# A change to a kernel

A Trainium2 kernel in raw Bass. Each change is traced through the code before it is run; then its result is given, and at the end why.

## The inputs

From the reference program:

~~~python
kernel_name = 'mk_vit_tower_d2_tok_img768_r4_7344de'
~~~

The reference program's inputs, by name, type and shape:

~~~text
x: float32 [4, 96, 96, 3]
L0_tok_W0: float32 [192, 192]
L0_tok_b0: float32 [192]
L0_tok_W1: float32 [768, 192]
L0_tok_b1: float32 [192]
L0_tok_W2: float32 [3072, 192]
L0_tok_b2: float32 [192]
L0_attn_W_real: float32 [8, 192, 32]
L0_attn_W_imag: float32 [8, 192, 32]
L0_attn_pw1: float32 [8, 16, 192]
L0_attn_pb1: float32 [8, 16]
L0_attn_pw2: float32 [8, 16]
L0_attn_pb2: float32 [8]
L0_attn_m_real: float32 [8, 64, 32]
L0_attn_m_imag: float32 [8, 64, 32]
L0_attn_values: float32 [8, 64, 192]
L0_attn_gate_w: float32 [8, 1536]
L0_attn_gate_b: float32 [8]
L0_attn_out_w: float32 [192, 192]
L0_attn_out_b: float32 [192]
L0_attn_beta: float32 []
L0_attn_P_real: float32 [32, 32]
L0_attn_P_imag: float32 [32, 32]
L0_attn_C_real: float32 [32, 32]
L0_attn_C_imag: float32 [32, 32]
L0_attn_enc_r_w: float32 [32, 192]
L0_attn_enc_i_w: float32 [32, 192]
L0_attn_r_out_w: float32 [192, 64]
L0_attn_r_out_b: float32 [192]
L0_attn_ew1: float32 [3, 192, 192]
L0_attn_eb1: float32 [3, 192]
L0_attn_eg: float32 [3, 192]
L0_attn_ebt: float32 [3, 192]
L0_attn_ew2: float32 [3, 192, 192]
L0_attn_eb2: float32 [3, 192]
L0_attn_rw1: float32 [16, 192]
L0_attn_rb1: float32 [16]
L0_attn_rw2: float32 [3, 16]
L0_attn_rb2: float32 [3]
L0_ffn_router_w: float32 [192, 7]
L0_ffn_routing_bias: float32 [7]
L0_ffn_sw_gate: float32 [192, 384]
L0_ffn_sw_up: float32 [192, 384]
L0_ffn_sw_down: float32 [384, 192]
L0_ffn_rw_gate: float32 [7, 192, 384]
L0_ffn_rw_up: float32 [7, 192, 384]
L0_ffn_rw_down: float32 [7, 384, 192]
L1_attn_in_proj_weight: float32 [576, 192]
L1_attn_in_proj_bias: float32 [576]
L1_attn_logit_scale: float32 [12, 1, 1]
L1_attn_head_scale: float32 [12, 1, 1]
L1_attn_out_w: float32 [192, 192]
L1_attn_out_b: float32 [192]
L1_ffn_ln1_w: float32 [192]
L1_ffn_ln2_w: float32 [192]
L1_ffn_c_attn_w: float32 [576, 192]
L1_ffn_c_proj_w: float32 [192, 192]
L1_ffn_w_g: float32 [8, 192]
L1_ffn_c_fc: float32 [8, 192, 768]
L1_ffn_c_proj_e: float32 [8, 768, 192]
~~~

## The kernel

This version passes the check below. Parts that the changes do not touch are left out, as marked.

~~~python
from contextlib import ExitStack
import concourse.bass as bass
from concourse import mybir
F32 = mybir.dt.float32
F32R = mybir.dt.float32r
BF16 = mybir.dt.bfloat16
ACT = mybir.ActivationFunctionType
ALU = mybir.AluOpType
X = mybir.AxisListType.X
B, IMG, C, D = 4, 96, 3, 192
SIDES = (8, 16, 32)
PATCHES = [(IMG // s) ** 2 for s in SIDES]
N = sum(PATCHES)
T = B * N
HALF = T // 2
TT = 126
NT = T // TT
DH = D // 2
# ... lines 19 to 30 left out
QT = 95
K1 = N - 128
KT = N + K1
BANKS = 8
BANK = 512
EPS = 1e-5
NEG = -1.0e30
class Ring:
    def __init__(self, bank_full, emptied):
        self.bank_full, self.emptied = bank_full, emptied
        self.n = 0
        self.count = {k: 0 for k in emptied}
        self.at = {}
        self.order = []
        self.skipped, self.ahead = 0, {}
        self.loops, self.bodies, self.before = {}, {}, {}
    def add(self, fills, times=1):
        first, base = self.n, dict(self.count)
        for key, eng in fills:
            self.count[eng] += 1
            self.at[key] = [self.n, eng, self.count[eng], len(fills) if times > 1 else 0, 0]
            self.ahead[key] = self.skipped
            self.order.append(key)
            self.n += 1
        if times > 1:
            assert len(fills) % BANKS == 0
            for z, (key, eng) in enumerate(fills):
                self.loops[key], self.bodies[key], self.before[key] = z, [f[0] for f in fills], base
                self.at[key][4] = self.count[eng] - base[eng]
            for eng in self.count:
                self.count[eng] += (times - 1) * (self.count[eng] - base[eng])
            self.n = first + times * len(fills)
            self.order += [fills[j][0] for j in range(len(fills))] * (times - 1)
# ... lines 64 to 68 left out
    def bank(self, key):
        return self.at[key][0] % BANKS
    def full(self, key, i=0, back=0):
        pos, _, _, stride, _ = self.at[key]
        pos -= back * stride + self.ahead[key]
        return self.bank_full, i * stride + (pos + 1) if stride else pos + 1
    def done(self, key, i=0, back=0):
        _, eng, nth, length, stride = self.at[key]
        nth -= back * stride
        assert nth > 0
        return self.emptied[eng], i * stride + nth if length else nth
    def free(self, key, i=0):
        pos, _, _, length, _ = self.at[key]
        if pos < BANKS:
            return None
        if length:
            offset = self.loops[key]
            body = self.bodies[key]
            if offset >= BANKS:
                return self.done(body[offset - BANKS], i)
            return self.done(body[offset - BANKS], i, back=1)
        pos -= BANKS
        while self.order[pos] is None:
            pos -= BANKS
        before = self.order[pos]
        own, inside = self.at[before][0], self.at[before][3]
        return self.done(before, (pos - own) // inside if inside else 0)
    def all_done(self, key):
        return [(self.emptied[e], n) for e, n in self.before[key].items() if n]
def vit_tower(nc, a, out):
    with ExitStack() as ctx:
        def sb(name, shape, dt=F32):
            return ctx.enter_context(nc.sbuf_tensor(name, shape, dt))
        def sem(name):
            return ctx.enter_context(nc.semaphore(name))
        banks = ctx.enter_context(nc.psum_tensor("bank", [128, BANKS * BANK], F32))
        psum = [banks[:, i * BANK:(i + 1) * BANK] for i in range(BANKS)]
        bank_full, emptied_v, emptied_s = sem("bank_full"), sem("emptied_v"), sem("emptied_s")
        ring = Ring(bank_full, {"v": emptied_v, "s": emptied_s})
        v_step = sem("v_step")
        ALL_LOADS = {}
        def loaded(name):
            if name not in ALL_LOADS:
                ALL_LOADS[name] = sem("ld_" + name)
            return ALL_LOADS[name], 16 * LOADS[name]
# ... lines 114 to 122 left out
        gT = big4[0:DH + 1, :].rearrange("p (c t) -> p c t", c=6)
# ... lines 124 to 131 left out
        xT = sb("xT", [DH + 1, 2, T])
        bn = sb("bn", [TT, 18, 6]); mv = sb("mv", [TT, 18, 2]); rstd = sb("rstd", [TT, 18])
# ... lines 134 to 145 left out
        half = sb("half", [TT, 2 * NT]); drop = sb("drop", [TT, 2 * NT])
# ... lines 147 to 159 left out
        pw2 = sb("pw2", [128, 8]); pb2 = sb("pb2", [TT, 8]); hones = sb("hones", [128, 2])
# ... lines 161 to 164 left out
        vp = sb("vp", [128, 4, D]); gm = sb("gm", [128, 4, 8])
# ... lines 166 to 168 left out
        prT = big1[:, :].rearrange("p (j t) -> p j t", j=4)
        big2 = sb("big2", [128, 4 * T])
        sqT = big2[:, :].rearrange("p (j t) -> p j t", j=4)
        pn = sb("pn", [TT, NT, 16]); pp = sb("pp", [TT, NT, 8]); pa = sb("pa", [TT, NT, 8]); rr = sb("rr", [TT, NT, 8])
# ... lines 173 to 177 left out
        x1 = big3[0:TT, :].rearrange("p (t n) -> p t n", t=NT)
        gts = sb("gts", [TT, NT, 8]); red = sb("red", [TT, NT]); gsum = sb("gsum", [TT, NT])
        h1 = sb("h1", [TT, NT, D]); h2 = sb("h2", [TT, NT, D])
# ... lines 181 to 187 stand in the diff
        rg = sb("rg", [TT, NT, 3])
        egb = sb("egb", [DH, 6, 2])
        h2T = h1T
        aT = big1[:, 0:3 * T].rearrange("p (m t) -> p m t", m=3)
# ... lines 192 to 201 left out
        over, before = (mt[0:TT, z * 64:(z + 1) * 64].rearrange("p (a b) -> p a b", a=8) for z in range(2))
# ... lines 203 to 207 left out
        LP = [(TT, 0), (TT, 0), (128, N - 64)]
# ... lines 209 to 238 left out
        zT, qT0, qsq, uu = (big4[0:r, z * T:(z + 1) * T] for z, r in enumerate((128, 64, 64, 128)))
# ... lines 240 to 245 left out
        LOADS = dict(route=3, qkv=4, l1=4, wq2=2, caus=5, moe=7, mask=2, tok7=1, const=5, tok8=3, tok16=2, t32=2, t32b=1, t32c=1, t32d=1, m=3, val=3, wp=4, small=6, b0=7, enc=3, ew1=2, ew2=3)
# ... lines 247 to 251 left out
        ring.add([(("h0", t), "v") for t in range(NT)])
        ring.add([("g", "v")])
# ... lines 254 to 262 stand in the diff
        ring.add([(("agT", t), "s") for t in range(NT)])
# ... lines 264 to 278 stand in the diff
        ring.add([("rt", "v")])
        pair = lambda u, m: [(("sg", u, m), "s"), (("su", u, m), "v")]
# ... lines 281 to 334 left out
        w_up = [sem(f"w_up{s}") for s in range(3)]; w_down = [sem(f"w_down{s}") for s in range(4)]
        sel1_r = sem("sel1_r"); oh1_r = sem("oh1_r"); eid_r = sem("eid_r"); row1_r = sem("row1_r"); oh1c_r = sem("oh1c_r")
        z1_set = sem("z1_set"); yd1_z = sem("yd1_z"); xd1_w = sem("xd1_w"); sca1 = sem("sca1")
        gat1 = [sem(f"gat1_{j}") for j in range(NJ)]; y1_in = [sem(f"y1_in{u}") for u in range(2)]
        m_fc = [sem(f"m_fc{s}") for s in range(2)]; m_pj = [sem(f"m_pj{s}") for s in range(2)]
        rsig_in = sem("rsig_in"); rsig = sem("rsig"); ssum_r = sem("ssum_r"); snorm = sem("snorm")
        lexp_in = sem("lexp_in"); lexp = sem("lexp"); lsexp_in = sem("lsexp_in"); lsexp = sem("lsexp"); o_ready = sem("o_ready")
        v_set = sem("v_set"); v_zero = sem("v_zero"); mlg = sem("mlg"); mexp = sem("mexp")
        sel_r = sem("sel_r"); oh_r = sem("oh_r")
        xd_w = sem("xd_w"); yd_z = sem("yd_z"); z_set = sem("z_set"); row_r = sem("row_r")
        gat = [sem(f"gat{z}") for z in range(NS)]; y_r = sem("y_r"); sca = sem("sca")
        y_in = [sem(f"y_in{u}") for u in range(2)]; y6_in = [sem(f"y6_in{u}") for u in range(2)]; sca6 = sem("sca6"); oh7_r = sem("oh7_r"); oh0_r = sem("oh0_r")
        xn_ready = sem("xn_ready")
        var_ready = sem("var_ready")
        std_ready = sem("std_ready")
        prep = sem("prep")
        sq_ready = sem("sq_ready")
# ... lines 352 to 358 stand in the diff
            def load(name, *pairs):
                s, n = loaded(name)
                assert len(pairs) * 16 == n, name
                for dst, src in pairs:
# ... lines 363 to 456 left out
        def _(te):
            def take(key, i=0):
                w = ring.free(key, i)
                if w:
                    te.wait_ge(*w)
                return psum[ring.bank(key)]
            def acc(o, pairs, first=True, last=True):
                for k, (l, r) in enumerate(pairs):
                    mm = te.matmul(o, l, r, start=first and k == 0, stop=last and k == len(pairs) - 1)
                return mm
            def spin(ps, n):
                for _ in range(n):
                    te.matmul(ps[:, 0:128], ident[:, :], ident[:, :], start=True, stop=True)
            def tr_pairs(name, src, xn_base, idle=0, groups=range(NT // 2)):
                for g in groups:
# ... lines 472 to 474 left out
                    for q in range(2):
                        t = 2 * g + q
                        te.wait_ge(xn_ready, xn_base + t + 1)
                        for k in range(2):
                            c0 = k * 252 + q * TT
# ... lines 480 to 517 left out
            te.wait_ge(*loaded("val"))
            for c in range(4):
                ps = take(("vp", c))
                acc(ps[:, 0:D], [(valT[:, k, c * 128:(c + 1) * 128], owT[:, k, :]) for k in range(2)])
                acc(ps[:, D:D + 16], [(valT[:, k, c * 128:(c + 1) * 128], gwT[:, k, c, :]) for k in range(2)]).then_inc(bank_full, 1)
            tr_pairs("ln0", xn, 0)
            te.wait_ge(*loaded("wp"))
            te.wait_ge(*ring.done(("ln0", 2)))
# ... lines 526 to 545 stand in the diff
                pq = [take(("ov", t, q)) for q in range(2)]
                for z in range(4):
                    for q in range(2):
                        r = slice(64 * q, 64 * q + 64)
                        mm = te.matmul(pq[q][0:TT, z * 128:(z + 1) * 128].rearrange("p (f s) -> p f s", f=2),
# ... lines 551 to 556 stand in the diff
                    te.wait_ge(vrow, 1)
# ... lines 558 to 577 stand in the diff
                    spin(ps, 5)
# ... lines 579 to 582 left out
            for t in range(NT):
                ps = take(("h1", t))
                te.wait_ge(*ring.done(("agT", t)))
                acc(ps[0:TT, 0:D], [(prT[:, j, t * TT:(t + 1) * TT], vp[:, j, :]) for j in range(4)]).then_inc(bank_full, 1)
            for g in range(NT // 2):
                ps = take(("h1T", g))
                for q in range(2):
                    t = 2 * g + q
                    te.wait_ge(*ring.done(("h1", t)))
                    for k in range(2):
                        c0 = k * 252 + q * TT
                        mm = te.transpose(ps[0:DH, c0:c0 + TT], h1[:, t, k * DH:(k + 1) * DH], ident[0:TT, 0:TT])
# ... lines 595 to 603 stand in the diff
            for t in range(NT):
# ... lines 605 to 608 left out
            for u in range(2):
# ... lines 610 to 623 stand in the diff
                ps = take(("rs", t))
                te.matmul(ps[0:TT, 0:D], uu[:, t * TT:(t + 1) * TT], roW[:, :], start=True, stop=True).then_inc(bank_full, 1)
            for g in range(NT // 2):
                ps = take(("h2T", g))
                if g == 0:
                    spin(ps, 10)
                for q in range(2):
                    t = 2 * g + q
                    te.wait_ge(*ring.done(("rs", t)))
                    for k in range(2):
                        c0 = k * 252 + q * TT
                        mm = te.transpose(ps[0:DH, c0:c0 + TT], h2[:, t, k * DH:(k + 1) * DH], ident[0:TT, 0:TT])
                mm.then_inc(bank_full, 1)
            te.wait_ge(*ring.done(("h2T", 2)))
# ... lines 638 to 651 stand in the diff
                    n0, n1 = (0, 384) if q == 0 else (384, 576)
# ... lines 653 to 666 stand in the diff
                te.wait_ge(*ring.done(("e1T", t // 3, 5)))
                for q in range(2):
                    ps = take(("y", t, q))
                    for z in range(2 - q):
                        e = 2 * q + z
                        mm = acc(ps[0:TT, z * D:(z + 1) * D],
                                 [(gT[0:kr(c), c, t * TT:(t + 1) * TT], ew2[0:kr(c), c, :]) for c in (2 * e, 2 * e + 1)])
                    mm.then_inc(bank_full, 1)
            tr_pairs("ln1", xn, NT, 16)
            te.wait_ge(*loaded("route"))
# ... lines 677 to 681 left out
            te.wait_ge(*loaded("moe"))
# ... lines 683 to 755 left out
            for r in range(3):
                for l in range(4):
                    ps = take(("qk", r, l))
                    for z in range(2) if r == 2 else (r,):
                        p, n0 = (64, 64 * z) if r == 2 else (TT, 0)
                        c0 = l * N + LP[r][1]
# ... lines 762 to 860 left out
            def y_columns(i):
                ps = take(("yb", i))
                for z in range(2):
                    te.wait_ge(*ring.done(("yt", i, z)))
                    for k in range(2):
                        c0 = k * N + z * (N - QT)
# ... lines 867 to 938 left out
            def first(e):
# ... lines 940 to 972 left out
        def _(ac):
            def full(key, i=0):
                ac.wait_ge(*ring.full(key, i))
                return psum[ring.bank(key)]
            def quad(key):
                c0 = ring.bank(key) * BANK
# ... lines 979 to 986 left out
            for u in range(2):
                for m in range(2):
                    ps = full(("emb", u, m))
                    ac.activation(byimg[m][:, 2 * u:2 * u + 2, 0:144], ps[0:DH, 0:288].rearrange("p (i n) -> p i n", i=2),
                                  ACT.Identity, bias=tokb[:, m, 0:1]).then_inc(emptied_s, 1)
            for m in range(2):
                ps = full(("e16", m))
                ac.activation(byimg[m][:, :, 144:180], ps[0:DH, 0:144].rearrange("p (i n) -> p i n", i=B),
                              ACT.Identity, bias=tokb[:, m, 1:2]).then_inc(emptied_s, 1)
            ps = full("norms")
            ac.activation(mi[:, 0:256], ps[:, 0:256], ACT.Sqrt)
            ac.activation(mi[0:64, 256:320], ps[0:64, 256:320], ACT.Sqrt).then_inc(emptied_s, 1)
            ps = full("e32")
            ac.activation(e32[:, :], ps[0:36, 0:D], ACT.Copy).then_inc(emptied_s, 1)
# ... lines 1001 to 1004 left out
            it.then_inc(emptied_s, 1)
            ac.wait_ge(var_ready, 1)
            ac.activation(rstd[:, 0:NT], rstd[:, 0:NT], ACT.Sqrt).then_inc(std_ready, 1)
            evac_pairs("ln0", xT)
            ac.wait_ge(*loaded("wp"))
# ... lines 1010 to 1024 stand in the diff
                    if t >= 2 and q == 0:
                        ac.wait_ge(ovr, t - 1)
                    ac.activation(ov2[:, t % 2, q:8:2, :], ps[0:TT, :].rearrange("p (a n) -> p a n", a=4),
                                  ACT.Square).then_inc(emptied_s, 1)
            for u in range(2):
                ps = full(("vb", u))
                ac.activation(vB[0:TT, u * HALF:(u + 1) * HALF], ps[0:TT, 0:HALF], ACT.Copy).then_inc(emptied_s, 1)
# ... lines 1032 to 1038 stand in the diff
            for t in range(NT):
                ps = full(("agT", t))
                ac.activation(prT[:, :, t * TT:(t + 1) * TT], ps[:, 0:504].rearrange("p (j t) -> p j t", j=4), ACT.Copy).then_inc(emptied_s, 1)
            evac_pairs("h1T", h1T)
            for u in range(2):
                cs = slice(u * HALF, (u + 1) * HALF)
# ... lines 1045 to 1053 stand in the diff
                ac.wait_ge(nm, t + 1)
                if t >= 2:
# ... lines 1056 to 1080 stand in the diff
            evac_pairs("ln1", xT)
            ac.wait_ge(rsig_in, 1)
            ac.activation(pv[:, :, 0:7], pv[:, :, 0:7], ACT.Sigmoid).then_inc(rsig, 1)
            for z in range(6):
# ... lines 1085 to 1087 left out
                ac.activation(sgS[:, z % 2, :], ps[:, 0:HALF], ACT.Silu).then_inc(emptied_s, 1)
            def tile_rows_in(j):
                ps = full(("tx", j))
                ac.activation(xe1[:, j % 2, :, :], ps[0:DH, 0:2 * TS].rearrange("p (k c) -> p k c", k=2), ACT.Copy).then_inc(emptied_s, 1)
            def tile_gate(j):
# ... lines 1093 to 1095 left out
                ac.activation(sg1[:, j % 2, :], ps[:, 0:FI], ACT.Silu).then_inc(emptied_s, 1)
# ... lines 1097 to 1190 left out
        def _(ve):
            n_step = [0]
            def st(inst):
                inst.then_inc(v_step, 1)
                n_step[0] += 1
            def own():
                ve.wait_ge(v_step, n_step[0])
            def full(key, i=0):
                ve.wait_ge(*ring.full(key, i))
                return psum[ring.bank(key)]
            def quad(key):
                c0 = ring.bank(key) * BANK
# ... lines 1203 to 1247 left out
            for t in range(NT):
                ps = full(("h0", t))
                ve.tensor_copy(h[:, t, :], ps[0:TT, 0:D]).then_inc(emptied_v, 1)
# ... lines 1251 to 1253 left out
            ve.tensor_copy(gsb[:, :], ps[0:64, 0:64]).then_inc(emptied_v, 1)
# ... lines 1255 to 1268 left out
            for c in range(4):
                ps = full(("vp", c))
# ... lines 1271 to 1295 stand in the diff
            own()
            ve.tensor_copy(vrep[:, :, :], bc(vtok[:, :], [TT, NT, TT])).then_inc(vrow, 1)
            for t in range(NT):
                av = att[:, t, :].rearrange("p (a s) -> p a s", a=8)
                ve.wait_ge(*ring.done(("ov", t, 1)))
# ... lines 1301 to 1306 stand in the diff
            st(ve.scalar_tensor_tensor(rr[:, :, :], pp[:, :, :], float(S0S) / S0D, rr[:, :, :], ALU.mult, ALU.add))
            own()
            st(ve.tensor_scalar(rr[:, :, :], rr[:, :, :], 1e-8, None, ALU.add))
            own()
            st(ve.reciprocal(rr[:, :, :], rr[:, :, :]))
            own()
            st(ve.tensor_tensor(pn[:, :, 0:8], pa[:, :, :], rr[:, :, :], ALU.mult))
            st(ve.scalar_tensor_tensor(pn[:, :, 8:16], pp[:, :, :], 1.0 / S0D, rr[:, :, :], ALU.mult, ALU.mult))
            own()
            for t in range(NT):
# ... lines 1317 to 1319 left out
                ve.tensor_tensor(av, av, bc(pn[:, t, 8:16], [TT, 8, 64]), ALU.add).then_inc(att_w, 1)
            ve.wait_ge(*loaded("l1"))
            ve.tensor_scalar(lsc[:, :, :], lsc[:, :, :], 4.605170185988092, None, ALU.min).then_inc(lsexp_in, 1)
            ps = full("gl")
            ve.tensor_tensor(gts[:, :, :], ps[0:TT, 0:48].rearrange("p (t n) -> p t n", t=NT),
                             gateb[:, :].unsqueeze(1).to_broadcast([TT, NT, 8]), ALU.add).then_inc(emptied_v, 1)
            ve.wait_ge(*ring.done("gl"))
            st(ve.tensor_reduce(red[:, :], gts[:, :, :], X, ALU.max))
            own()
            ve.tensor_tensor(gts[:, :, :], gts[:, :, :], bc(red[:, :], [TT, NT, 8]), ALU.subtract).then_inc(plog, 1)
# ... lines 1330 to 1338 left out
                ve.tensor_tensor(av, av, bc(gts[:, t, :], [TT, 8, 64]), ALU.mult).then_inc(att_g, 1)
            for t in range(NT):
# ... lines 1341 to 1355 stand in the diff
                n = HALF if t % 3 == 1 else N
                c0 = (t // 3) * HALF + (0 if t % 3 < 2 else N)
                ve.wait_ge(*ring.done(("S", t)))
                ve.tensor_tensor_reduce(ex[:, t % 2, 0:n], ex[:, t % 2, 0:n], vB[0:TT, c0:c0 + n], 1.0, 0.0,
                                        ALU.mult, ALU.add, nei[:, t:t + 1]).then_inc(e_used, 1)
            ve.wait_ge(*ring.done(("vb", 1)))
            for t in range(NT):
                n = HALF if t % 3 == 1 else N
                c0 = (t // 3) * HALF + (0 if t % 3 < 2 else N)
                ps = full(("S", t))
                st(ve.tensor_reduce(red[:, t:t + 1], ps[0:TT, 0:n], X, ALU.max))
                own()
                ve.tensor_scalar(nmax[:, t:t + 1], red[:, t:t + 1], -SQ, None, ALU.mult).then_inc(nm, 1)
# ... lines 1369 to 1374 stand in the diff
            st(ve.tensor_tensor(nei[:, :], nei[:, :], esum[:, :], ALU.mult))
            own()
            ve.wait_ge(bsig, 1)
# ... lines 1378 to 1387 left out
            st(ve.tensor_tensor(sc1[:, :], sc2[:, :], nq[:, :], ALU.mult))
            for t in range(NT):
                st(ve.scalar_tensor_tensor(h2[:, t, :], rob[:, :], sc2[:, t:t + 1], h1[:, t, :], ALU.mult, ALU.add))
            own()
# ... lines 1392 to 1398 stand in the diff
            ve.wait_ge(*ring.done("rl"))
# ... lines 1400 to 1428 stand in the diff
                    ps = full(("y", t, e // 2))
                    own()
                    it = ve.scalar_tensor_tensor(h[:, t, :], ps[0:TT, (e % 2) * D:(e % 2 + 1) * D], rg[:, t, e:e + 1], h[:, t, :],
# ... lines 1432 to 1434 left out
                    else:
                        it.then_inc(emptied_v, 1)
# ... lines 1437 to 1578 left out
            def squares(r):
                p = LP[r][0]
                ve.tensor_reduce(ssum2[0:p, r, :, :], sqk[r][0:p, :, :].rearrange("p l (a d) -> p l a d", d=AD), X, ALU.add).then_inc(ssum_r, 1)
# ... lines 1582 to 1657 left out
            r1, r2, var = rstd[:, 0:NT], rstd[:, NT:2 * NT], mv[:, 0:NT, 1]
# ... lines 1659 to 1830 left out
            for what, e in ORDER:
                if what == "xt":
                    rows_in(e)
                elif what == "pj":
                    rows_out(e)
                    if e == ME - 2:
                        ve.wait_ge(hb, 2 * NT)
# ... lines 1838 to 1852 left out
        def _(po):
            po.wait_ge(*loaded("b0"))
            po.wait_ge(*ring.full(("ln0", 2)))
            for t in range(NT):
                po.tensor_tensor(xn[:, t, :], xn[:, t, :], outb[:, :], ALU.add).then_inc(xob, 1)
# ... lines 1858 to 1863 stand in the diff
            po.wait_ge(yd1_z, 16)
            po.wait_ge(xd1_w, 32)
            po.wait_ge(row1_r, 1)
            for j in range(NJ):
                po.indirect_dma_start(xg1[:, j, :], None, xd1[:, :], bass.IndirectOffsetOnAxis(row1[:, j:j + 1], 0),
                                      bounds_check=2 * T - 1, oob_is_err=False).then_inc(gat1[j], 16)
            for j in range(NJ - 2):
                po.wait_ge(*ring.done(("td", j)))
                po.indirect_dma_start(yd1[:, :], bass.IndirectOffsetOnAxis(row1[:, j:j + 1], 0), yo1[:, j, :], None,
                                      bounds_check=2 * T - 1, oob_is_err=False).then_inc(sca1, 16)
            for i in range(B):
                po.wait_ge(*ring.full(("oT", i // 2, 1)))
                po.memset(v32[i], 0.0).then_inc(v_zero, 1)
            po.wait_ge(o_ready, 12)
            for s in range(2):
                po.memset(nmx[s], 0.0)
            po.wait_ge(v_zero, B)
            for i in range(B):
                po.memset(v32[i][:, :, :, AD], 1.0)
            po.tensor_scalar(nid, ident[0:QT, 0:QT], -1.0, None, ALU.mult).then_inc(v_set, 1)
            po.wait_ge(*ring.full(("q2", 0, 0)))
            po.memset(zero, 0.0).then_inc(z_set, 1)
# ... lines 1886 to 1905 left out
def lay_out(x, n):
    import numpy as np
    a = {}
    def put(name, v):
        v = np.ascontiguousarray(v)
        a[name] = v.astype(np.float32) if v.dtype == np.float64 else v
# ... lines 1912 to 1930 left out
    pr, pi, cr, ci = (l0(k).T for k in ("P_real", "P_imag", "C_real", "C_imag"))
# ... lines 1932 to 1937 left out
    pw2 = np.zeros((8, 16, 8), np.float32)
# ... lines 1939 to 1944 left out
    put("pb2", l0("pb2")); put("gateb", l0("gate_b")); put("outb", l0("out_b")); put("beta", l0("beta").reshape(1))
    put("rob", l0("r_out_b")); put("rb2", l0("rb2"))
    put("encT", rows(np.concatenate([l0("enc_r_w"), l0("enc_i_w")]).T, DH))
    wr, wi = l0("r_out_w").T[:32], l0("r_out_w").T[32:]
# ... lines 1949 to 1955 stand in the diff
    put("ew2", rows(l0("ew2").transpose(0, 2, 1).reshape(576, D), DH)); put("eb2", l0("eb2").reshape(1, 3, D))
    f = lambda k: n["L0_ffn_" + k]
    put("rwt", rows(f("router_w"), DH)); put("rbias", f("routing_bias"))
    put("tri8", (np.arange(8)[None, :] < np.arange(8)[:, None]).astype(np.float32).reshape(64))
# ... lines 1960 to 2007 left out
~~~

## The check

Each version is built for the chip and then run in the instruction-level simulator with its race detector on. The run must end, and the outputs must be finite and agree with the reference within bounds. A version can fail by a data race, a semaphore race, a deadlock, NaN or inf, wrong values, a read of memory that it has not written, or a refusal by the build. The simulator fills memory that was never written with NaN and refuses most reads of bytes that still belong to an earlier tile.

## Change 1, to the kernel above

~~~diff
--- before.py
+++ after.py
@@ -181,7 +181,7 @@
         h1T = sb("h1T", [DH + 1, 2, T])
         encT = sb("encT", [DH, 2, 64])
         roW = sb("roW", [128, D]); rob = sb("rob", [TT, D]); ones = sb("ones", [128, 1]); sg4 = sb("sg4", [128, 1])
-        imgL = sb("imgL", [2, TT]); imgR = sb("imgR", [2, HALF])
+        imgL = sb("imgL", [2, TT], BF16); imgR = sb("imgR", [2, HALF], BF16)
         nmax = sb("nmax", [TT, NT]); esum = sb("esum", [TT, NT]); ex = sb("ex", [TT, 2, HALF]); nei = sb("nei", [TT, NT])
         sc1 = sb("sc1", [TT, NT]); sc2 = sb("sc2", [TT, NT]); nq = sb("nq", [TT, NT])
         rw1 = sb("rw1", [DH + 1, 2, 16]); r1T = sb("r1T", [16, T]); rw2 = sb("rw2", [16, 3]); rb2 = sb("rb2", [TT, 3])
@@ -254,9 +254,11 @@
         ring.add([(("vp", c), "v") for c in range(4)])
         ring.add(LN("ln0"))
         ring.add([(("z", u), "s") for u in range(2)])
-        ring.add([(("pr", j, u), "v") for j in range(4) for u in range(2)])
+        ring.add([(("pr", j, u), "v") for j in range(2) for u in range(2)])
+        ring.add([("pl", "v")])
+        ring.add([(("pr", j, u), "v") for j in range(2, 4) for u in range(2)])
+        ring.add([(("ov", t, q), "s") for t in range(NT) for q in range(2)])
         ring.add([("pn", "v")])
-        ring.add([(("ov", t, q), "s") for t in range(NT) for q in range(2)])
         ring.add([(("vb", u), "s") for u in range(2)])
         ring.add([(("aT", t), "s") for t in range(NT)])
         ring.add([("gl", "v")])
@@ -264,15 +266,16 @@
         ring.add([(("h1", t), "v") for t in range(NT)])
         ring.add(LN("h1T"))
         ring.add([(("enc", u), "s") for u in range(2)])
+        ring.add([(("S", t), "s") for t in range(NT)])
         ring.add([("nq", "v")])
         ring.add([((n, u), e) for u in range(2) for n, e in (("u1", "s"), ("u2", "v"))])
-        ring.add([(("S", t), "s") for t in range(NT)])
         ring.add([(("rs", t), "v") for t in range(NT)])
         ring.add(LN("h2T"))
+        ring.add([(("e1", t, q), "s") for t in range(NT) for q in range(2)])
         ring.add([(("r1", u), "s") for u in range(2)])
+        ring.add([(("e1T", 0, c), "s") for c in range(6)])
         ring.add([("rl", "v")])
-        ring.add([(("e1", t, q), "s") for t in range(NT) for q in range(2)])
-        ring.add([(("e1T", u, c), "s") for u in range(2) for c in range(6)])
+        ring.add([(("e1T", 1, c), "s") for c in range(6)])
         ring.add([(("y", t, q), "v") for t in range(NT) for q in range(2)])
         FC = [(0, 1), (2, 3), (4,), (5,)]
         ring.add(LN("ln1"))
@@ -352,7 +355,7 @@
         plog = sem("plog"); psig = sem("psig"); vrow = sem("vrow"); att_w = sem("att_w"); att_g = sem("att_g")
         gexp = sem("gexp"); ovr = sem("ovr"); nm = sem("nm"); e_used = sem("e_used")
         xob = sem("xob"); ones_set = sem("ones_set"); hh = sem("hh"); hb = sem("hb")
-        rlog = sem("rlog"); rexp = sem("rexp"); e1n = sem("e1n"); bsig = sem("bsig"); stored = sem("stored")
+        e1_var = sem("e1_var"); e1_std = sem("e1_std"); rlog = sem("rlog"); rexp = sem("rexp"); e1n = sem("e1n"); bsig = sem("bsig"); stored = sem("stored")
         block = ctx.enter_context(nc.Block())
         @block.sync
         def _(sp):
@@ -526,20 +529,19 @@
             for u in range(2):
                 cs = slice(u * HALF, (u + 1) * HALF)
                 acc(take(("z", u))[:, 0:HALF], [(pw1[:, k, :], xT[0:DH, k, cs]) for k in range(2)]).then_inc(bank_full, 1)
-            for j in range(4):
-                for u in range(2):
-                    cs = slice(u * HALF, (u + 1) * HALF)
-                    acc(take(("pr", j, u))[:, 0:HALF],
-                        [(wp[:, k, j * 128:(j + 1) * 128], xT[0:DH, k, cs]) for k in range(2)]).then_inc(bank_full, 1)
-            ps = take("pn")
+            def projections(js):
+                for j in js:
+                    for u in range(2):
+                        cs = slice(u * HALF, (u + 1) * HALF)
+                        acc(take(("pr", j, u))[:, 0:HALF],
+                            [(wp[:, k, j * 128:(j + 1) * 128], xT[0:DH, k, cs]) for k in range(2)]).then_inc(bank_full, 1)
+            projections(range(0, 2))
+            ps = take("pl")
             te.wait_ge(*ring.done(("z", 1)))
-            te.wait_ge(sq_ready, 8)
-            for t in range(NT):
-                cs = slice(t * TT, (t + 1) * TT)
-                for j in range(4):
-                    te.matmul(ps[0:TT, t * 16 + 2 * j:t * 16 + 2 * j + 2], sqT[:, j, cs], hones[:, :], start=True, stop=True)
-                mm = te.matmul(ps[0:TT, t * 16 + 8:t * 16 + 16], zT[:, cs], pw2[:, :], start=True, stop=True)
+            for t in range(NT):
+                mm = te.matmul(ps[0:TT, t * 8:t * 8 + 8], zT[:, t * TT:(t + 1) * TT], pw2[:, :], start=True, stop=True)
             mm.then_inc(bank_full, 1)
+            projections(range(2, 4))
             te.wait_ge(*ring.done(("pr", 3, 1)))
             te.wait_ge(prep, 6)
             for t in range(NT):
@@ -551,6 +553,12 @@
                                        prT[r, z, t * TT:(t + 1) * TT], mT[r, :, z, :], start=True, stop=True)
                         if z == 3:
                             mm.then_inc(bank_full, 1)
+            ps = take("pn")
+            te.wait_ge(sq_ready, 8)
+            for t in range(NT):
+                for j in range(4):
+                    mm = te.matmul(ps[0:TT, t * 8 + 2 * j:t * 8 + 2 * j + 2], sqT[:, j, t * TT:(t + 1) * TT], hones[:, :], start=True, stop=True)
+            mm.then_inc(bank_full, 1)
             for u in range(2):
                 ps = take(("vb", u))
                 if u == 0:
@@ -558,20 +566,23 @@
                 for t in range(3):
                     mm = te.matmul(ps[0:TT, t * TT:(t + 1) * TT], vrep[:, 3 * u + t, :], ident[0:TT, 0:TT], start=True, stop=True)
                 mm.then_inc(bank_full, 1)
+            te.wait_ge(*ring.done(("vp", 3)))
+            pg = psum[ring.bank("gl")]
+            def gate_logits(t):
+                te.wait_ge(*ring.done(("aT", t)))
+                return acc(pg[0:TT, t * 8:(t + 1) * 8], [(sqT[:, j, t * TT:(t + 1) * TT], gm[:, j, :]) for j in range(4)])
             for t in range(NT):
                 ps = take(("aT", t))
                 if t == 0:
-                    spin(ps, 22)
+                    te.wait_ge(*ring.free("gl"))
+                    spin(ps, 8)
                 te.wait_ge(att_w, t + 1)
                 for j in range(4):
                     mm = te.transpose(ps[:, j * TT:(j + 1) * TT], att[:, t, j * 128:(j + 1) * 128], ident[0:TT, 0:TT])
                 mm.then_inc(bank_full, 1)
-            ps = take("gl")
-            te.wait_ge(*ring.done(("vp", 3)))
-            for t in range(NT):
-                te.wait_ge(*ring.done(("aT", t)))
-                mm = acc(ps[0:TT, t * 8:(t + 1) * 8], [(sqT[:, j, t * TT:(t + 1) * TT], gm[:, j, :]) for j in range(4)])
-            mm.then_inc(bank_full, 1)
+                if t >= 1:
+                    gate_logits(t - 1)
+            gate_logits(NT - 1).then_inc(bank_full, 1)
             for t in range(NT):
                 ps = take(("agT", t))
                 if t == 0:
@@ -595,9 +606,18 @@
                 mm.then_inc(bank_full, 1)
             te.wait_ge(*ring.done(("h1T", 2)))
             te.wait_ge(*loaded("enc"))
+            te.wait_ge(*loaded("small"))
             for u in range(2):
                 cs = slice(u * HALF, (u + 1) * HALF)
                 acc(take(("enc", u))[0:64, 0:HALF], [(encT[:, k, :], h1T[0:DH, k, cs]) for k in range(2)]).then_inc(bank_full, 1)
+            for t in range(NT):
+                ps = take(("S", t))
+                c0 = (t // 3) * HALF + (0 if t % 3 < 2 else N)
+                n = HALF if t % 3 == 1 else N
+                if t % 3 == 1:
+                    te.matmul(ps[0:TT, 0:n], imgL[:, :], imgR[:, :], start=True, stop=False)
+                acc(ps[0:TT, 0:n], [(h1T[0:DH, k, t * TT:(t + 1) * TT], h1T[0:DH, k, c0:c0 + n]) for k in range(2)],
+                    first=t % 3 != 1).then_inc(bank_full, 1)
             ps = take("nq")
             te.wait_ge(sq_ready, 10)
             te.wait_ge(*loaded("small"))
@@ -610,14 +630,6 @@
                 cs = slice(u * HALF, (u + 1) * HALF)
                 for z in range(2):
                     te.matmul(take((("u1", "u2")[z], u))[:, 0:HALF], enU[:, z, :], qT0[:, cs], start=True, stop=True).then_inc(bank_full, 1)
-            for t in range(NT):
-                ps = take(("S", t))
-                c0 = (t // 3) * HALF + (0 if t % 3 < 2 else N)
-                n = HALF if t % 3 == 1 else N
-                pairs = [(h1T[0:DH, k, t * TT:(t + 1) * TT], h1T[0:DH, k, c0:c0 + n]) for k in range(2)]
-                if t % 3 == 1:
-                    pairs.append((imgL[:, :], imgR[:, :]))
-                acc(ps[0:TT, 0:n], pairs).then_inc(bank_full, 1)
             te.wait_ge(*ring.done(("u2", 1)))
             te.wait_ge(prep, 11)
             for t in range(NT):
@@ -638,14 +650,6 @@
             te.wait_ge(ones_set, 2)
             def kr(k):
                 return DH + 1 if k % 2 == 0 else DH
-            for u in range(2):
-                cs = slice(u * HALF, (u + 1) * HALF)
-                acc(take(("r1", u))[0:16, 0:HALF], [(rw1[0:kr(k), k, :], h2T[0:kr(k), k, cs]) for k in range(2)]).then_inc(bank_full, 1)
-            ps = take("rl")
-            te.wait_ge(*ring.done(("r1", 1)))
-            for t in range(NT):
-                mm = te.matmul(ps[0:TT, t * 3:t * 3 + 3], r1T[:, t * TT:(t + 1) * TT], rw2[:, :], start=True, stop=True)
-            mm.then_inc(bank_full, 1)
             te.wait_ge(*loaded("ew1"))
             for t in range(NT):
                 for q in range(2):
@@ -653,14 +657,24 @@
                     acc(take(("e1", t, q))[0:TT, 0:n1 - n0],
                         [(h2T[0:kr(k), k, t * TT:(t + 1) * TT], ew1[0:kr(k), k, n0:n1]) for k in range(2)]).then_inc(bank_full, 1)
             for u in range(2):
+                cs = slice(u * HALF, (u + 1) * HALF)
+                acc(take(("r1", u))[0:16, 0:HALF], [(rw1[0:kr(k), k, :], h2T[0:kr(k), k, cs]) for k in range(2)]).then_inc(bank_full, 1)
+            def hidden_columns(u, idle=0):
                 for c in range(6):
                     ps = take(("e1T", u, c))
-                    if u == c == 0:
-                        spin(ps, 24)
+                    if c == 0:
+                        spin(ps, idle)
                     te.wait_ge(e1n, 9 * (u + 1))
                     for t in range(3):
                         mm = te.transpose(ps[0:DH, t * TT:(t + 1) * TT], x1[:, 3 * u + t, c * DH:(c + 1) * DH], ident[0:TT, 0:TT])
                     mm.then_inc(bank_full, 1)
+            hidden_columns(0, 4)
+            ps = take("rl")
+            te.wait_ge(*ring.done(("r1", 1)))
+            for t in range(NT):
+                mm = te.matmul(ps[0:TT, t * 3:t * 3 + 3], r1T[:, t * TT:(t + 1) * TT], rw2[:, :], start=True, stop=True)
+            mm.then_inc(bank_full, 1)
+            hidden_columns(1)
             te.wait_ge(*loaded("ew2"))
             te.wait_ge(ones_set, 3)
             for t in range(NT):
@@ -1010,15 +1024,18 @@
             for u in range(2):
                 ps = full(("z", u))
                 ac.activation(zT[:, u * HALF:(u + 1) * HALF], ps[:, 0:HALF], ACT.Silu, bias=pb1[:, 0:1]).then_inc(emptied_s, 1)
-            for j in range(4):
-                for u in range(2):
-                    ac.wait_ge(*ring.done(("pr", j, u)))
-                    cs = slice(u * HALF, (u + 1) * HALF)
-                    ac.activation(sqT[:, j, cs], prT[:, j, cs], ACT.Square).then_inc(sq_ready, 1)
-            ac.wait_ge(plog, 1)
+            def squares(js):
+                for j in js:
+                    for u in range(2):
+                        ac.wait_ge(*ring.done(("pr", j, u)))
+                        cs = slice(u * HALF, (u + 1) * HALF)
+                        ac.activation(sqT[:, j, cs], prT[:, j, cs], ACT.Square).then_inc(sq_ready, 1)
+            squares(range(0, 2))
+            ac.wait_ge(*ring.done("pl"))
             ac.activation(pp[:, :, :], pn[:, :, 8:16], ACT.Sigmoid).then_inc(psig, 1)
             ac.wait_ge(*loaded("b0"))
             ac.activation(beta[:, :], beta[:, :], ACT.Sigmoid).then_inc(bsig, 1)
+            squares(range(2, 4))
             for t in range(NT):
                 for q in range(2):
                     ps = full(("ov", t, q))
@@ -1032,7 +1049,7 @@
             for t in range(NT):
                 ps = full(("aT", t))
                 ac.activation(sqT[:, :, t * TT:(t + 1) * TT], ps[:, 0:504].rearrange("p (j t) -> p j t", j=4), ACT.Copy).then_inc(emptied_s, 1)
-            ac.wait_ge(plog, 2)
+            ac.wait_ge(plog, 1)
             ac.activation(gts[:, :, :], gts[:, :, :], ACT.Exp).then_inc(gexp, 1)
             ac.wait_ge(lsexp_in, 1)
             ac.activation(lsc[:, :, :], lsc[:, :, :], ACT.Exp).then_inc(lsexp, 1)
@@ -1045,9 +1062,6 @@
                 ps = full(("enc", u))
                 ac.activation(qsq[:, cs], ps[0:64, 0:HALF], ACT.Square).then_inc(sq_ready, 1)
                 ac.activation(qT0[:, cs], ps[0:64, 0:HALF], ACT.Copy).then_inc(emptied_s, 1)
-            for u in range(2):
-                ps = full(("u1", u))
-                ac.activation(uu[:, u * HALF:(u + 1) * HALF], ps[:, 0:HALF], ACT.Copy).then_inc(emptied_s, 1)
             for t in range(NT):
                 ps = full(("S", t))
                 n = HALF if t % 3 == 1 else N
@@ -1056,25 +1070,30 @@
                     ac.wait_ge(e_used, t - 1)
                 ac.activation(ex[:, t % 2, 0:n], ps[0:TT, 0:n], ACT.Exp, bias=nmax[:, t:t + 1], scale=SQ,
                               accum_out=esum[:, t:t + 1]).then_inc(emptied_s, 1)
+            for u in range(2):
+                ps = full(("u1", u))
+                ac.activation(uu[:, u * HALF:(u + 1) * HALF], ps[:, 0:HALF], ACT.Copy).then_inc(emptied_s, 1)
             evac_pairs("h2T", h2T)
+            for t in range(NT):
+                for q in range(2):
+                    n0, n1 = (0, 384) if q == 0 else (384, 576)
+                    ps = full(("e1", t, q))
+                    ac.activation(x1[:, t, n0:n1], ps[0:TT, 0:n1 - n0], ACT.Copy).then_inc(emptied_s, 1)
+            ac.wait_ge(e1_var, 1)
+            ac.activation(rstd[:, 0:9], rstd[:, 0:9], ACT.Sqrt).then_inc(e1_std, 1)
+            ac.wait_ge(var_ready, 2)
+            ac.activation(rstd[:, 9:18], rstd[:, 9:18], ACT.Sqrt).then_inc(std_ready, 1)
             for u in range(2):
                 cs = slice(u * HALF, (u + 1) * HALF)
                 ps = full(("r1", u))
                 ac.activation(r1T[:, cs], ps[0:16, 0:HALF], ACT.Gelu).then_inc(emptied_s, 1)
-            for t in range(NT):
-                for q in range(2):
-                    n0, n1 = (0, 384) if q == 0 else (384, 576)
-                    ps = full(("e1", t, q))
-                    ac.activation(x1[:, t, n0:n1], ps[0:TT, 0:n1 - n0], ACT.Copy).then_inc(emptied_s, 1)
-            ac.wait_ge(rlog, 1)
-            ac.activation(rg[:, :, :], rg[:, :, :], ACT.Exp).then_inc(rexp, 1)
-            ac.wait_ge(var_ready, 2)
-            ac.activation(rstd[:, :], rstd[:, :], ACT.Sqrt).then_inc(std_ready, 1)
             for u in range(2):
                 for c in range(6):
                     ps = full(("e1T", u, c))
                     ac.activation(gT[0:DH, c, u * HALF:(u + 1) * HALF], ps[0:DH, 0:HALF], ACT.Gelu,
                                   scale=egb[:, c, 0:1], bias=egb[:, c, 1:2]).then_inc(emptied_s, 1)
+            ac.wait_ge(rlog, 1)
+            ac.activation(rg[:, :, :], rg[:, :, :], ACT.Exp).then_inc(rexp, 1)
             ac.wait_ge(var_ready, 3)
             ac.activation(rstd[:, 0:NT], rstd[:, 0:NT], ACT.Sqrt).then_inc(std_ready, 1)
             ac.activation(esum[0:1, 3:4], ones[0:1, 0:1], ACT.Sigmoid)
@@ -1271,25 +1290,23 @@
                 ve.tensor_copy(gm[0:64, c, :], ps[0:64, D:D + 8])
                 ve.tensor_copy(gm[64:128, c, :], ps[64:128, D + 8:D + 16])
                 ve.tensor_copy(vp[:, c, :], ps[:, 0:D]).then_inc(emptied_v, 1)
-            for j in range(4):
-                for u in range(2):
-                    ps = full(("pr", j, u))
-                    ve.tensor_copy(prT[:, j, u * HALF:(u + 1) * HALF], ps[:, 0:HALF]).then_inc(emptied_v, 1)
+            def projected_out(js):
+                for j in js:
+                    for u in range(2):
+                        ps = full(("pr", j, u))
+                        ve.tensor_copy(prT[:, j, u * HALF:(u + 1) * HALF], ps[:, 0:HALF]).then_inc(emptied_v, 1)
+            projected_out(range(0, 2))
             ve.wait_ge(*loaded("b0"))
-            ps = full("pn")
-            ve.tensor_copy(pn[:, :, :], ps[0:TT, 0:96].rearrange("p (t n) -> p t n", t=NT)).then_inc(emptied_v, 1)
-            ve.wait_ge(*ring.done("pn"))
-            ve.tensor_tensor(pn[:, :, 8:16], pn[:, :, 8:16], pb2[:, :].unsqueeze(1).to_broadcast([TT, NT, 8]), ALU.add).then_inc(plog, 1)
-            st(ve.tensor_scalar(pn[:, :, 0:8], pn[:, :, 0:8], 1e-24, None, ALU.max))
-            own()
-            st(ve.reciprocal(pn[:, :, 0:8], pn[:, :, 0:8]))
+            ps = full("pl")
+            ve.tensor_tensor(pn[:, :, 8:16], ps[0:TT, 0:48].rearrange("p (t n) -> p t n", t=NT),
+                             pb2[:, :].unsqueeze(1).to_broadcast([TT, NT, 8]), ALU.add).then_inc(emptied_v, 1)
+            projected_out(range(2, 4))
             ve.wait_ge(psig, 1)
             st(ve.tensor_scalar(pp[:, :, :], pp[:, :, :], 0.95, None, ALU.mult))
             own()
             st(ve.tensor_scalar(pa[:, :, :], pp[:, :, :], -1.0, 1.0, ALU.mult, ALU.add))
             st(ve.tensor_reduce(ptok[:, :], pp[:, :, :], X, ALU.add))
             own()
-            st(ve.tensor_tensor(pa[:, :, :], pa[:, :, :], pn[:, :, 0:8], ALU.mult))
             st(ve.tensor_scalar(ptok[:, :], ptok[:, :], 1.0 / S0H, None, ALU.mult))
             own()
             st(ve.tensor_scalar(vtok[:, :], ptok[:, :], -1.0, 1.0, ALU.mult, ALU.add))
@@ -1301,6 +1318,12 @@
                 ve.tensor_tensor(av, ov2[:, t % 2, :, 0:64], ov2[:, t % 2, :, 64:128], ALU.add).then_inc(ovr, 1)
                 ve.wait_ge(ovr, t + 1)
                 st(ve.tensor_reduce(rr[:, t, :], av, X, ALU.add))
+            ps = full("pn")
+            ve.tensor_scalar(pn[:, :, 0:8], ps[0:TT, 0:48].rearrange("p (t n) -> p t n", t=NT), 1e-24, None, ALU.max).then_inc(emptied_v, 1)
+            ve.wait_ge(*ring.done("pn"))
+            st(ve.reciprocal(pn[:, :, 0:8], pn[:, :, 0:8]))
+            own()
+            st(ve.tensor_tensor(pa[:, :, :], pa[:, :, :], pn[:, :, 0:8], ALU.mult))
             own()
             st(ve.tensor_tensor(rr[:, :, :], rr[:, :, :], pa[:, :, :], ALU.mult))
             own()
@@ -1341,15 +1364,6 @@
                 ps = full(("h1", t))
                 ve.wait_ge(xob, t + 1)
                 ve.tensor_tensor(h1[:, t, :], ps[0:TT, 0:D], xn[:, t, :], ALU.add).then_inc(emptied_v, 1)
-            ps = full("nq")
-            ve.tensor_scalar(nq[:, :], ps[0:TT, 0:NT], 1e-24, None, ALU.max).then_inc(emptied_v, 1)
-            ve.wait_ge(*ring.done("nq"))
-            st(ve.reciprocal(nq[:, :], nq[:, :]))
-            for u in range(2):
-                ps = full(("u2", u))
-                ve.wait_ge(*ring.done(("u1", u)))
-                cs = slice(u * HALF, (u + 1) * HALF)
-                ve.tensor_tensor(uu[:, cs], uu[:, cs], ps[:, 0:HALF], ALU.mult).then_inc(emptied_v, 1)
             ve.wait_ge(*loaded("enc"))
             ve.tensor_scalar(roW[:, :], roW[:, :], sg4[:, 0:1], None, ALU.mult).then_inc(prep, 1)
             def coupled(t):
@@ -1369,6 +1383,15 @@
                 if t >= 1:
                     coupled(t - 1)
             coupled(NT - 1)
+            ps = full("nq")
+            ve.tensor_scalar(nq[:, :], ps[0:TT, 0:NT], 1e-24, None, ALU.max).then_inc(emptied_v, 1)
+            for u in range(2):
+                ps = full(("u2", u))
+                ve.wait_ge(*ring.done(("u1", u)))
+                cs = slice(u * HALF, (u + 1) * HALF)
+                ve.tensor_tensor(uu[:, cs], uu[:, cs], ps[:, 0:HALF], ALU.mult).then_inc(emptied_v, 1)
+            ve.wait_ge(*ring.done("nq"))
+            st(ve.reciprocal(nq[:, :], nq[:, :]))
             ve.wait_ge(e_used, NT)
             st(ve.reciprocal(esum[:, :], esum[:, :]))
             own()
@@ -1392,7 +1415,34 @@
             for t in range(NT):
                 ps = full(("rs", t))
                 ve.scalar_tensor_tensor(h2[:, t, :], ps[0:TT, 0:D], sc1[:, t:t + 1], h2[:, t, :], ALU.mult, ALU.add).then_inc(emptied_v, 1)
-            ve.memset(gT[DH:DH + 1, :, :], 1.0).then_inc(ones_set, 1)
+            def hidden_stats(t):
+                ve.wait_ge(*ring.done(("e1", t, 1)))
+                for e in range(3):
+                    st(ve.bn_stats(bn[:, 3 * t + e, :], x1[:, t, e * D:(e + 1) * D]))
+                own()
+                for e in range(3):
+                    st(ve.bn_aggr(mv[:, 3 * t + e, :], bn[:, 3 * t + e, :]))
+            def hidden_normed(u):
+                half = slice(9 * u, 9 * u + 9)
+                st(ve.reciprocal(rstd[:, half], rstd[:, half]))
+                own()
+                for z in range(9 * u, 9 * u + 9):
+                    t, e = z // 3, z % 3
+                    ve.tensor_scalar(x1[:, t, e * D:(e + 1) * D], x1[:, t, e * D:(e + 1) * D], mv[:, z, 0:1], rstd[:, z:z + 1],
+                                     ALU.subtract, ALU.mult).then_inc(e1n, 1)
+            for t in range(3):
+                hidden_stats(t)
+            own()
+            ve.tensor_scalar(rstd[:, 0:9], mv[:, 0:9, 1], EPS, None, ALU.add).then_inc(e1_var, 1)
+            hidden_stats(3)
+            ve.wait_ge(e1_std, 1)
+            hidden_normed(0)
+            hidden_stats(4)
+            hidden_stats(5)
+            own()
+            ve.tensor_scalar(rstd[:, 9:18], mv[:, 9:18, 1], EPS, None, ALU.add).then_inc(var_ready, 1)
+            ve.wait_ge(std_ready, 2)
+            hidden_normed(1)
             ps = full("rl")
             ve.tensor_tensor(rg[:, :, :], ps[0:TT, 0:18].rearrange("p (t n) -> p t n", t=NT),
                              rb2[:, :].unsqueeze(1).to_broadcast([TT, NT, 3]), ALU.add).then_inc(emptied_v, 1)
@@ -1400,29 +1450,13 @@
             st(ve.tensor_reduce(red[:, :], rg[:, :, :], X, ALU.max))
             own()
             ve.tensor_tensor(rg[:, :, :], rg[:, :, :], bc(red[:, :], [TT, NT, 3]), ALU.subtract).then_inc(rlog, 1)
-            for t in range(NT):
-                ve.wait_ge(*ring.done(("e1", t, 1)))
-                for e in range(3):
-                    st(ve.bn_stats(bn[:, 3 * t + e, :], x1[:, t, e * D:(e + 1) * D]))
-                own()
-                for e in range(3):
-                    st(ve.bn_aggr(mv[:, 3 * t + e, :], bn[:, 3 * t + e, :]))
-            own()
-            ve.tensor_scalar(rstd[:, :], mv[:, :, 1], EPS, None, ALU.add).then_inc(var_ready, 1)
             ve.wait_ge(rexp, 1)
             st(ve.tensor_reduce(gsum[:, :], rg[:, :, :], X, ALU.add))
             own()
             st(ve.reciprocal(gsum[:, :], gsum[:, :]))
             own()
             st(ve.tensor_tensor(rg[:, :, :], rg[:, :, :], bc(gsum[:, :], [TT, NT, 3]), ALU.mult))
-            ve.wait_ge(std_ready, 2)
-            st(ve.reciprocal(rstd[:, :], rstd[:, :]))
-            own()
-            for t in range(NT):
-                for e in range(3):
-                    z = 3 * t + e
-                    ve.tensor_scalar(x1[:, t, e * D:(e + 1) * D], x1[:, t, e * D:(e + 1) * D], mv[:, z, 0:1], rstd[:, z:z + 1],
-                                     ALU.subtract, ALU.mult).then_inc(e1n, 1)
+            own()
             for t in range(NT):
                 ve.wait_ge(hb, t + 1)
                 for e in range(3):
@@ -1858,6 +1892,9 @@
             for t in range(NT):
                 po.wait_ge(*ring.done(("rs", t)))
                 po.tensor_tensor(h[:, t, :], h[:, t, :], h2[:, t, :], ALU.add).then_inc(hb, 1)
+            po.wait_ge(hb, NT)
+            po.memset(gT[DH:DH + 1, 0:6:2, :], 1.0).then_inc(ones_set, 1)
+            po.wait_ge(ones_set, 3)
             po.wait_ge(*ring.full(("e1T", 1, 5)))
             po.memset(big3[:, :], 0.0).then_inc(z1_set, 1)
             po.wait_ge(z1_set, 1)
@@ -1949,7 +1986,7 @@
     put("roW", np.concatenate([wr, wr, wi, wi]))
     il = np.zeros((2, TT), np.float32); il[0, :N - TT] = 1; il[1, N - TT:] = 1
     ir = np.zeros((2, HALF), np.float32); ir[0, N:] = NEG; ir[1, :N] = NEG
-    put("imgL", il); put("imgR", ir)
+    put("imgL", il.astype(mybir.dt.np(BF16))); put("imgR", ir.astype(mybir.dt.np(BF16)))
     put("rw1", rows(l0("rw1").T, DH)); put("rb1", l0("rb1").reshape(1, 16)); put("rw2", l0("rw2").T)
     put("ew1", rows(l0("ew1").transpose(2, 0, 1).reshape(D, 576), DH)); put("eb1", l0("eb1").reshape(1, 576))
     put("egb", np.stack([l0("eg").reshape(6, DH), l0("ebt").reshape(6, DH)], -1).transpose(1, 0, 2))
~~~

### Trace

1. Hunks, in diff order.
 - imgL and imgR become BF16.
 - Ring order: "pl" (v) between pr j=1 and j=2; "pn" after ov; S before nq; e1 before r1; e1T split around rl.
 - New semaphores e1_var, e1_std.
 - Tensor queue: `projections`, pl, pn after ov, gl matmuls interleaved with aT, S after enc with the image matmul first, e1/r1/e1T/rl reordered.
 - Scalar queue: squares split, sigmoid after pl, S before u1, e1 and two Sqrts before r1, rg Exp last.
 - Vector queue: pl and pn evacuated apart, nq and u2 after S, `hidden_stats`/`hidden_normed` by halves, rl afterwards.
 - Pool: the gT ones row, rows 0:6:2.
 - lay_out casts imgL and imgR to bf16.

2. Does each consumer's order match its ring count? The v keys run pr(0..1) x4, pl, pr(2..3) x4, pn, gl, h1, nq, u2, rs, rl, y. Vector code does `projected_out(range(0, 2))`, pl, `projected_out(range(2, 4))`, the ov loop, pn, gl, h1, S maxima, nq, u2, rs, statistics, rl, y: same. The s keys run z, ov, vb, aT, agT, h1T, enc, S, u1, h2T, e1, r1, e1T; Scalar emits the same. Tensor increments bank_full in ring order, because gl increments only after aT 5.

3. pl. Tensor waits z 1, then six matmuls write columns 0:48. Vector adds pb2 from PSUM into pn[8:16]; one PSUM input is legal. Scalar waits `ring.done("pl")` and writes pp, raising psig to 1. Could Scalar and Vector block each other? Vector waits psig only after pr 2..3; Scalar needs only pr 0..1 and pl for it. No cycle. plog now has one increment, by the gts subtraction, and the Scalar wait became `plog, 1`: consistent.

4. pn after ov. Tensor waits sq_ready 8, which Scalar reaches before ov. Vector clamps to 1e-24, waits its own done("pn"), takes the reciprocal, `own()`, multiplies pa, `own()`, then uses pa. pa's first write was covered by earlier own() calls. sqT is overwritten by aT evacuation only after att_w, which Vector gives after pn is drained, so the pn matmuls have read it.

5. gl during aT. Put pn at position p: vb p+1, p+2, aT p+3..p+8, gl p+9. Is gl's bank shared with a live aT? gl is on bank (p+1) mod 8, vb 0's; aT banks are p+3..p+8, none equal. `te.wait_ge(*ring.free("gl"))` waits for vb 0 emptied, before t=0. First trip: aT 0 only; t=1: aT 1, then gate_logits(0) after aT 0 is done; last: gate_logits(5) increments. Each logits group is complete before the next start flag clears bits in that bank, so no sum is lost; the PSUM page of the Trainium skill says that only a group still open suffers.

6. S before nq. With s the first S position: S s..s+5, nq s+6, u1 s+7, u2 s+8 (bank of S 0). u2 therefore waits S 0, which Scalar frees after nm 1. Vector does all S maxima and coupled sums before nq; Scalar does S before u1; `coupled` needs S done and Scalar needs e_used t-1. For t=2 Scalar needs e_used 1, given by coupled(0), issued right after nm 2; coupled(0) needs S 0 done. Scalar at t=2 also needs nm 3, issued after that. No cycle. nq's clamp is covered by done("nq") before its reciprocal, and own() precedes the product with esum.

7. Image mask. For t=1 and 4, n=378: a bf16 matmul starts the group over 0:378, then two k matmuls run with `first=False`, so start is false for k=0. Both operands of the first are bf16 and the 2x126 and 2x378 shapes agree. Values 0, 1 and about -1e30 survive bf16's range; the masked scores remain hugely negative, unmasked gain zero. Tensor now waits `loaded("small")` before S. The DRAM declaration of these inputs is left out; tile and array dtypes agree.

8. e1 to y. Index from e1: e1 0..11, r1 12..13, e1T(0) 14..19, rl 20, e1T(1) 21..26, y from 27. rl needs r1 0 freed (20-8=12); Scalar runs r1 after both Sqrts, which depend only on e1 and Vector statistics. Does Vector wait for anything behind r1? It waits e1_std and std_ready 2, then normalises; rl comes after. e1T(1,0) needs r1 1; e1T(1,1..5) need e1T(0,0..4); y 28 needs rl. Exp runs after all Gelus and needs rlog; Vector gives rlog after e1n 18. No ring closes.

9. Halves: hidden_stats(0..2) fill mv 0..8; own(); rstd[0:9] raises e1_var to 1; Scalar Sqrt raises e1_std. Meanwhile stats(3) writes mv 9..11: disjoint. hidden_normed(0) makes nine e1n; hidden_columns(0) waits 9 and reads t 0..2. Then stats 4, 5, own(), rstd[9:18], var_ready 2, std_ready 2, nine more, wait 18. Later waits at 3 stay valid. `half` is a local name only.

10. Pool ones row. gT rows c=0,2,4 at partition 96 lie over zT's columns, qsq's columns (rows 0..63 only) and unassigned columns 4T..5T as printed. Could zT still be read? Pool follows rs done, behind the pl matmuls on Tensor. uu's columns (3T..4T) are not c=0,2,4. kr(c)=97 exactly for even c, so odd rows are never read. Scalar's gT writes stay on partitions 0..95. Tensor waits ones_set 3 before y. The first two ones_set increments are left out; the third comes after hb 6, after rs, and the wait for 2 sits behind h2T, so it fits the old counting.

11. big3 memset: Pool waits full e1T(1,5), still the last e1T; x1's last readers are those transposes, and bank_full grows in order. Unbroken.

12. Weighing: no fault found. The riskiest new access is gl's matmuls writing a bank early beside aT evacuation; `te.wait_ge(*ring.free("gl"))` and the differing bank close it. Remaining doubt lies in omitted lines: the bf16 declaration and the first ones_set increments. The forecast is a pass.

Verdict before the run: it passes the check (chance of passing: 85 in 100).

### Result

The version passed the check. It also gave the right result on a Trainium2 chip.

## Why change 1 passed

A near version failed with a data race:

~~~text
RaceCondition: Serialization hazard (Pool instruction with Q7 core 6 writing SBUF partitions 96-111 then Pool instruction with Q7 core 0 writing SBUF partitions 96-111): the earlier instruction is Pool instruction #17 and engine Pool is only synchronized with Pool instructions through #11 when the current instruction issues; two Q7 cores both reading, or both writing, the same 16 SBUF partitions at the same time can corrupt data and hang the Pool engine (seen on trn2 hardware). Make the Pool engine wait for the earlier instruction's completion before it issues the current one.
Earlier instruction:
[cut]
~~~

From that version to this one:

~~~diff
--- before.py
+++ after.py
@@ -1893,5 +1893,7 @@
                 po.wait_ge(*ring.done(("rs", t)))
                 po.tensor_tensor(h[:, t, :], h[:, t, :], h2[:, t, :], ALU.add).then_inc(hb, 1)
+            po.wait_ge(hb, NT)
             po.memset(gT[DH:DH + 1, 0:6:2, :], 1.0).then_inc(ones_set, 1)
+            po.wait_ge(ones_set, 3)
             po.wait_ge(*ring.full(("e1T", 1, 5)))
             po.memset(big3[:, :], 0.0).then_inc(z1_set, 1)
~~~

The most fragile place is on Pool, around `po.memset(gT[DH:DH + 1, 0:6:2, :], 1.0)`. This operand starts at partition 96, so its core 0 works on partitions 96-111. The preceding `po.tensor_tensor(h[:, t, :], ...)` starts at partition 0 and spans 126 partitions, so its core 6 owns 96-111. Pool issue order does not hold one core back for another, and the two writes go to different buffers, so data dependence gives no order either.

The near version lacked both added waits. Its message names exactly this shape: "Q7 core 6 writing SBUF partitions 96-111 then Pool instruction with Q7 core 0", with Pool synchronised only through #11 while #17 was outstanding. #17 is likely the last `h` add; the printed part does not name it.

`po.wait_ge(hb, NT)` makes all six adds complete first. `po.wait_ge(ones_set, 3)` does the same before `po.memset(big3[:, :], 0.0)`, whose core 6 would meet that core 0 again. `ring.full(("e1T", 1, 5))` does not cover it, because Tensor waits for `ones_set` 3 only after those transposes. A version lacking only the second wait is not run.

The deciding rule, that two cores both reading, or both writing, one 16-partition group need a completion wait, comes from the message.

The trace in hindsight. Steps 5, 6 and 8 decided the ring: recounted, gl falls on vb 0's bank, u2 on S 0's, rl on r1 0's, and y 28 on rl's. Step 10 handled the ones row only through the data under `gT` and the `ones_set` count, and step 11 treated the `big3` memset only through x1. Neither asked which Q7 cores share partitions 96-111, so neither gave `po.wait_ge(hb, NT)` or `po.wait_ge(ones_set, 3)` its purpose. The risk ranked highest in step 12 was the gl bank instead. Step 2 rested on the unprinted `LN`, step 7 on the unprinted DRAM declaration of imgL and imgR, step 10 on the first two `ones_set` increments. The pass settles these for this version.

To carry over. When a change adds a Pool instruction whose operand starts at another partition than its Pool neighbours, map the cores from each operand's start and check for a completion wait on both sides, even if the buffers differ.
